# A change to a kernel

A Trainium2 kernel in Tile for eight cores. Each change is traced through the code before it is run; then its result is given, and at the end why.

## The inputs

From the reference program:

~~~python
kernel_name = 'mk_xattn_seq_d2_seqx_r8_6285d1'
~~~

The reference program's inputs, by name, type and shape, before any split over the cores:

~~~text
x: bfloat16 [4, 256, 512]
ctx_4096: bfloat16 [4, 1601, 512]
fside_BxSxS_0: bfloat16 [4, 256, 256]
~~~

## The kernel

This version passes the check below.

~~~python
from concourse import bass, mybir
from concourse.masks import make_identity
F32 = mybir.dt.float32
BF16 = mybir.dt.bfloat16
ACT = mybir.ActivationFunctionType
OP = mybir.AluOpType
BIG = -1.0e30
def input_shard_spec():
    b = (("core_a", "core_b"), None, None)
    return {"x": b, "ctx_4096": b}
def kernel(tc, ins, outs):
    nc = tc.nc
    x, ctx, w = ins["x"], ins["ctx_4096"], ins["fside_BxSxS_0"]
    out = outs[0]
    with (
        tc.sbuf_pool(name="const", bufs=1) as const,
        tc.sbuf_pool(name="work", bufs=2) as work,
    ):
        ident_f = const.tile([128, 128], F32, name="ident_f")
        ident = const.tile([128, 128], BF16, name="ident")
        neg_half = const.tile([128, 128], F32, name="neg_half")
        make_identity(nc, ident_f[:])
        nc.vector.tensor_copy(ident[:], ident_f[:])
        nc.vector.memset(neg_half[:], -0.5)
        c_sb = const.tile([128, 12, 512], BF16, name="c_sb")
        c_tail = const.tile([128, 512], BF16, name="c_tail")
        x_sb = const.tile([128, 2, 512], BF16, name="x_sb")
        w_sb = const.tile([128, 4, 2, 256], BF16, name="w_sb")
        main = ctx[0, 0:1536, :].rearrange("(p k) m -> p k m", k=12)
        nc.sync.dma_start(out=c_tail[0:65, :], in_=ctx[0, 1536:1601, :])
        for j in range(4):
            eng = nc.scalar if j % 2 else nc.sync
            eng.dma_start(out=c_sb[:, 3 * j : 3 * j + 3, :], in_=main[:, 3 * j : 3 * j + 3, :])
        nc.sync.dma_start(out=x_sb[:], in_=x[0].rearrange("(c p) n -> p c n", p=128))
        nc.scalar.dma_start(out=w_sb[:], in_=w.rearrange("b (o p) i -> p b o i", p=128))
        wt = const.tile([128, 4, 2, 256], BF16, name="wt")
        at = const.tile([128, 4, 512], BF16, name="at")
        p_sb = [const.tile([128, 512], BF16, name=f"p{c}") for c in range(2)]
        ks = [(c_sb[:, k, :], 128) for k in range(12)] + [(c_tail[0:65, :], 65)]
        with (
            tc.psum_pool(name="pg", bufs=1) as pg,
            tc.psum_pool(name="pt", bufs=2) as pt,
        ):
            d_sb = const.tile([128, 512], F32, name="d_sb")
            gs = []
            for t in range(4):
                g = pg.tile([128, 512], F32, name=f"g{t}")
                gs.append(g)
                for k, (c, n) in enumerate(ks):
                    nc.tensor.matmul(
                        g[:], c[:, t * 128 : (t + 1) * 128], c, start=(k == 0), stop=(k == 12)
                    )
                nc.vector.tensor_tensor(
                    d_sb[:, t * 128 : (t + 1) * 128], g[:, t * 128 : (t + 1) * 128], ident_f[:], op=OP.mult
                )
            for b in range(4):
                for i in range(2):
                    tp = pt.tile([128, 256], BF16, name="tp")
                    for o in range(2):
                        nc.tensor.transpose(
                            tp[:, o * 128 : (o + 1) * 128], w_sb[:, b, o, i * 128 : (i + 1) * 128], ident[:]
                        )
                    nc.scalar.copy(wt[:, b, i, :], tp[:])
            for t in range(4):
                g = gs[t]
                nc.tensor.matmul(g[:], neg_half[:], d_sb[:], start=False, stop=True, skip_group_check=True)
                m8 = work.tile([128, 8], F32, name="m8")
                r = work.tile([128, 512], BF16, name="r")
                nc.vector.max(out=m8[:], in_=g[:])
                nc.vector.match_replace(out=r[:], in_to_replace=m8[:], in_values=g[:], imm_value=BIG)
                tp = pt.tile([128, 512], BF16, name="tp2")
                for j in range(4):
                    nc.tensor.transpose(
                        tp[:, j * 128 : (j + 1) * 128], r[:, j * 128 : (j + 1) * 128], ident[:]
                    )
                for j in range(4):
                    dst, src = at[:, j, t * 128 : (t + 1) * 128], tp[:, j * 128 : (j + 1) * 128]
                    if j == t:
                        nc.vector.scalar_tensor_tensor(
                            out=dst, in0=src, scalar=BIG / 10, in1=ident[:], op0=OP.is_le, op1=OP.add
                        )
                    else:
                        nc.vector.tensor_scalar(out=dst, in0=src, scalar1=BIG / 10, scalar2=None, op0=OP.is_le)
        mine = const.tile([128, 2, 512], BF16, name="mine")
        every = const.tile([128, 8, 1024], BF16, name="every")
        with tc.psum_pool(name="pp", bufs=1) as pp, tc.psum_pool(name="pz", bufs=1) as pz:
            pts = [[pp.tile([128, 256], F32, name=f"pt{o}{h}") for h in range(2)] for o in range(2)]
            for o in range(2):
                for h in range(2):
                    nc.tensor.matmul(
                        pts[o][h][:], ident[:], x_sb[:, o, h * 256 : (h + 1) * 256], start=True, stop=True
                    )
            for blk in range(8):
                b = blk % 4
                for h in range(2):
                    for o in range(2):
                        xb = work.tile([128, 256], BF16, name="xb")
                        nc.scalar.copy(xb[:], pts[o][h][:])
                        nc.vector.scalar_tensor_tensor(
                            out=p_sb[o][:, h * 256 : (h + 1) * 256], in0=xb[:], scalar=0.01, in1=xb[:],
                            op0=OP.mult, op1=OP.max,
                        )
                zt = work.tile([128, 4, 256], BF16, name="zt")
                for j in range(4):
                    z = pz.tile([128, 256], F32, name=f"z{j}")
                    for i in range(2):
                        nc.tensor.matmul(
                            z[:], p_sb[i][:, j * 128 : (j + 1) * 128], wt[:, b, i, :], start=(i == 0), stop=(i == 1)
                        )
                    nc.vector.tensor_scalar(out=zt[:, j, :], in0=z[:], scalar1=1.0 / 9.0, scalar2=None, op0=OP.mult)
                for h in range(2):
                    for o in range(2):
                        for j in range(4):
                            nc.tensor.matmul(
                                pts[o][h][:],
                                zt[:, j, o * 128 : (o + 1) * 128],
                                at[:, j, h * 256 : (h + 1) * 256],
                                start=False,
                                stop=(j == 3),
                                skip_group_check=True,
                            )
            for o in range(2):
                for h in range(2):
                    nc.vector.tensor_copy(mine[:, o, h * 256 : (h + 1) * 256], pts[o][h][:])
        with tc.collective(replica_groups=[list(range(8))], shared_outs=[every[:]], sems=1) as cc:
            (recv,) = cc.sems
            cc.remote_dma_broadcast_einops(
                every[:], mine[:].rearrange("p o n -> p (o n)"), remote_sem=recv, repeat="R p f -> S p R f"
            )
            cc.wait_inc(recv, 16, acquire=[every[:]])
        for b in range(4):
            nc.sync.dma_start(
                out=out[b].rearrange("(o p) n -> p o n", p=128),
                in_=every[:, 2 * b, :].rearrange("p (o n) -> p o n", o=2),
            )
~~~

## The check

Each version is built for the chip and then run in the instruction-level simulator with its race detector on. The run must end, and the outputs must be finite and agree with the reference within bounds. A version can fail by a data race, a semaphore race, a deadlock, NaN or inf, wrong values, a read of memory that it has not written, or a refusal by the build. The simulator fills memory that was never written with NaN and refuses most reads of bytes that still belong to an earlier tile. Tile gives a tile its slot at its first write; tiles of one tag take their slots in the order in which the code first writes them, while other ready work may be reordered; a deadlock over slots is found when the kernel is built.

## Change 1, to the kernel above

~~~diff
--- before.py
+++ after.py
@@ -1,13 +1,35 @@
+from contextlib import ExitStack
 from concourse import bass, mybir
+from concourse.libnrt import get_dma_mask_from_physical, PhysicalAddress, logical_to_physical_core_id
 from concourse.masks import make_identity
 F32 = mybir.dt.float32
 BF16 = mybir.dt.bfloat16
 ACT = mybir.ActivationFunctionType
 OP = mybir.AluOpType
+POOL = mybir.EngineType.Pool
+SP = mybir.EngineType.SP
+ACTE = mybir.EngineType.Activation
 BIG = -1.0e30
+NODE = 128
 def input_shard_spec():
     b = (("core_a", "core_b"), None, None)
     return {"x": b, "ctx_4096": b}
+def _target(arm, rank):
+    lg = arm.logical
+    dst = lg - lg % 8 + rank
+    phys = logical_to_physical_core_id(dst % NODE, arm.node_id_4 & 1, trn_type="TRN2")
+    pa = PhysicalAddress.from_phys(phys)
+    assert phys // 8 == arm.pa.phys // 8
+    return pa, get_dma_mask_from_physical(arm.pa.phys, phys)
+def _mask_from(arm, src, dst):
+    lg = arm.logical - arm.logical % 8
+    phys = [
+        logical_to_physical_core_id((lg + r) % NODE, arm.node_id_4 & 1, trn_type="TRN2") for r in (src, dst)
+    ]
+    return get_dma_mask_from_physical(*phys)
+def _arms(tc, *engines):
+    for arm in tc.SwitchCoreId(list(engines), n=2 * NODE):
+        yield arm, arm.logical % 8
 def kernel(tc, ins, outs):
     nc = tc.nc
     x, ctx, w = ins["x"], ins["ctx_4096"], ins["fside_BxSxS_0"]
@@ -15,121 +37,149 @@
     with (
         tc.sbuf_pool(name="const", bufs=1) as const,
         tc.sbuf_pool(name="work", bufs=2) as work,
+        tc.psum_pool(name="ps", bufs=1) as ps,
+        ExitStack() as stack,
     ):
+        c_sb = const.tile([128, 12, 512], BF16, name="c_sb")
+        c_tail = const.tile([128, 512], BF16, name="c_tail")
+        x_sb = const.tile([128, 2, 512], BF16, name="x_sb")
+        w_sb = const.tile([128, 4, 2, 256], BF16, name="w_sb")
+        at_own = [const.tile([128, 4, 128], BF16, name=f"at_own{t}") for t in range(2)]
+        at_peer = [const.tile([128, 4, 128], BF16, name=f"at_peer{t}") for t in range(2)]
+        mine = const.tile([128, 2, 256], BF16, name="mine")
+        gat = [const.tile([128, 2, 2, 256], BF16, name=f"gat{b}") for b in range(4)]
+        main = ctx[0, 0:1536, :].rearrange("(p k) m -> p k m", k=12)
+        for j in range(4):
+            eng = nc.scalar if j % 2 else nc.sync
+            eng.dma_start(out=c_sb[:, 3 * j : 3 * j + 3, :], in_=main[:, 3 * j : 3 * j + 3, :])
+        nc.sync.dma_start(out=c_tail[0:65, :], in_=ctx[0, 1536:1601, :])
+        h_sp = nc.sync.partition_id() % 2
+        xr = x[0].rearrange("(c p) n -> p c n", p=128)
+        nc.sync.dma_start(out=x_sb[:, :, 0:256], in_=xr[:, :, bass.ds(h_sp * 256, 256)])
+        nc.sync.dma_start(out=x_sb[:, :, 256:512], in_=xr[:, :, bass.ds(256 - h_sp * 256, 256)])
+        nc.scalar.dma_start(out=w_sb[:], in_=w.rearrange("b (o p) i -> p b o i", p=128))
+        h_pe = nc.tensor.partition_id() % 2
         ident_f = const.tile([128, 128], F32, name="ident_f")
         ident = const.tile([128, 128], BF16, name="ident")
         neg_half = const.tile([128, 128], F32, name="neg_half")
         make_identity(nc, ident_f[:])
         nc.vector.tensor_copy(ident[:], ident_f[:])
         nc.vector.memset(neg_half[:], -0.5)
-        c_sb = const.tile([128, 12, 512], BF16, name="c_sb")
-        c_tail = const.tile([128, 512], BF16, name="c_tail")
-        x_sb = const.tile([128, 2, 512], BF16, name="x_sb")
-        w_sb = const.tile([128, 4, 2, 256], BF16, name="w_sb")
-        main = ctx[0, 0:1536, :].rearrange("(p k) m -> p k m", k=12)
-        nc.sync.dma_start(out=c_tail[0:65, :], in_=ctx[0, 1536:1601, :])
+        cc = stack.enter_context(
+            tc.collective(
+                replica_groups=[list(range(8))],
+                shared_outs=[t[:] for t in at_peer] + [t[:] for t in gat],
+                sems=6,
+            )
+        )
+        a_sems, f_sems = cc.sems[0:2], cc.sems[2:6]
+        banks = [f"bank{i}" for i in range(8)]
+        def psum(i, shape, dt=F32):
+            return ps.tile(shape, dt, name=f"ps{i}", tag=banks[i])
+        ks = [(c_sb[:, k, :], 128) for k in range(12)] + [(c_tail[0:65, :], 65)]
+        g = [psum(t, [128, 512]) for t in range(2)]
+        for k, (c, _) in enumerate(ks):
+            for t in range(2):
+                nc.tensor.matmul(
+                    g[t][:], c[:, bass.ds(h_pe * 256 + t * 128, 128)], c, start=(k == 0), stop=(k == 12)
+                )
+        sq = const.tile([128, 12, 512], F32, name="sq")
+        sqt = const.tile([128, 512], F32, name="sqt")
+        nc.gpsimd.memset(sqt[:], 0.0)
         for j in range(4):
-            eng = nc.scalar if j % 2 else nc.sync
-            eng.dma_start(out=c_sb[:, 3 * j : 3 * j + 3, :], in_=main[:, 3 * j : 3 * j + 3, :])
-        nc.sync.dma_start(out=x_sb[:], in_=x[0].rearrange("(c p) n -> p c n", p=128))
-        nc.scalar.dma_start(out=w_sb[:], in_=w.rearrange("b (o p) i -> p b o i", p=128))
+            nc.scalar.square(sq[:, 3 * j : 3 * j + 3, :], c_sb[:, 3 * j : 3 * j + 3, :])
+        nc.scalar.square(sqt[0:65, :], c_tail[0:65, :])
+        acc = sq[:, 0, :]
+        for k in (1, 3, 4, 6, 7, 9, 10):
+            nc.vector.tensor_tensor(sq[:, 0, :], acc, sq[:, k, :], op=OP.add)
+        for k in (5, 8, 11):
+            nc.gpsimd.tensor_tensor(sq[:, 2, :], sq[:, 2, :], sq[:, k, :], op=OP.add)
+        nc.vector.tensor_tensor(sq[:, 0, :], acc, sqt[:], op=OP.add)
+        nc.vector.tensor_tensor(sq[:, 0, :], acc, sq[:, 2, :], op=OP.add)
+        rp = psum(2, [128, 512])
+        nc.tensor.matmul(rp[:], neg_half[:], acc, start=True, stop=True)
+        r_sb = const.tile([128, 512], F32, name="r_sb")
+        nc.scalar.copy(r_sb[:], rp[:])
         wt = const.tile([128, 4, 2, 256], BF16, name="wt")
-        at = const.tile([128, 4, 512], BF16, name="at")
-        p_sb = [const.tile([128, 512], BF16, name=f"p{c}") for c in range(2)]
-        ks = [(c_sb[:, k, :], 128) for k in range(12)] + [(c_tail[0:65, :], 65)]
-        with (
-            tc.psum_pool(name="pg", bufs=1) as pg,
-            tc.psum_pool(name="pt", bufs=2) as pt,
-        ):
-            d_sb = const.tile([128, 512], F32, name="d_sb")
-            gs = []
+        for b in range(4):
+            tp = psum(3 + b % 2, [128, 2, 256], BF16)
+            for i in range(2):
+                for o in range(2):
+                    nc.tensor.transpose(
+                        tp[:, i, o * 128 : (o + 1) * 128], w_sb[:, b, o, i * 128 : (i + 1) * 128], ident[:]
+                    )
+            nc.scalar.copy(wt[:, b, :, :], tp[:])
+        for t in range(2):
+            s_sb = work.tile([128, 512], F32, name="s_sb")
+            m8 = work.tile([128, 8], F32, name="m8")
+            r = work.tile([128, 512], BF16, name="r")
+            nc.vector.tensor_tensor(s_sb[:], g[t][:], r_sb[:], op=OP.add)
+            nc.vector.max(out=m8[:], in_=s_sb[:])
+            nc.vector.match_replace(out=r[:], in_to_replace=m8[:], in_values=s_sb[:], imm_value=BIG)
+            tp = psum(t, [128, 4, 128], BF16)
+            for j in range(4):
+                off = (h_pe * 256 + j * 128) if j < 2 else (256 - h_pe * 256 + (j - 2) * 128)
+                nc.tensor.transpose(tp[:, j, :], r[:, bass.ds(off, 128)], ident[:])
+            nc.vector.tensor_scalar(out=at_own[t][:], in0=tp[:], scalar1=BIG / 10, scalar2=None, op0=OP.is_le)
+            nc.vector.tensor_tensor(at_own[t][:, t, :], at_own[t][:, t, :], ident[:], op=OP.add)
+            for arm, rank in _arms(tc, POOL):
+                pa, mask = _target(arm, rank ^ 1)
+                cc.remote_dma(
+                    at_peer[t][:], at_own[t][:], remote_sem=a_sems[t], pid=pa.pnc, routing_id=pa.rid,
+                    dma_engine_mask=mask,
+                )
+            cc.wait_inc(a_sems[t], 16, acquire=[at_peer[t][:]])
+        p_sb = const.tile([128, 2, 512], BF16, name="p_sb")
+        pts = [None] * 4
+        def rhs(t, j):
+            return at_own[t][:, j, :] if t < 2 else at_peer[t - 2][:, (j + 2) % 4, :]
+        for blk in range(8):
+            b = blk % 4
+            zt = work.tile([128, 4, 256], BF16, name="zt")
             for t in range(4):
-                g = pg.tile([128, 512], F32, name=f"g{t}")
-                gs.append(g)
-                for k, (c, n) in enumerate(ks):
-                    nc.tensor.matmul(
-                        g[:], c[:, t * 128 : (t + 1) * 128], c, start=(k == 0), stop=(k == 12)
-                    )
-                nc.vector.tensor_tensor(
-                    d_sb[:, t * 128 : (t + 1) * 128], g[:, t * 128 : (t + 1) * 128], ident_f[:], op=OP.mult
+                cols = slice(t * 128, (t + 1) * 128)
+                if blk == 0:
+                    xb = x_sb[:, :, cols]
+                else:
+                    xt = work.tile([128, 2, 128], BF16, name="xb")
+                    nc.scalar.copy(xt[:], pts[t][:])
+                    xb = xt[:]
+                nc.vector.scalar_tensor_tensor(
+                    out=p_sb[:, :, cols], in0=xb, scalar=0.01, in1=xb, op0=OP.mult, op1=OP.max
                 )
-            for b in range(4):
+                z = psum(4 + t, [128, 256])
                 for i in range(2):
-                    tp = pt.tile([128, 256], BF16, name="tp")
+                    nc.tensor.matmul(z[:], p_sb[:, i, cols], wt[:, b, i, :], start=(i == 0), stop=(i == 1))
+                nc.scalar.mul(zt[:, t, :], z[:], 1.0 / 9.0)
+            if blk == 0:
+                for t in range(4):
+                    pts[t] = psum(t, [128, 2, 128])
                     for o in range(2):
-                        nc.tensor.transpose(
-                            tp[:, o * 128 : (o + 1) * 128], w_sb[:, b, o, i * 128 : (i + 1) * 128], ident[:]
+                        nc.tensor.matmul(
+                            pts[t][:, o, :], ident[:], x_sb[:, o, t * 128 : (t + 1) * 128],
+                            start=(o == 0), stop=True, skip_group_check=True,
                         )
-                    nc.scalar.copy(wt[:, b, i, :], tp[:])
-            for t in range(4):
-                g = gs[t]
-                nc.tensor.matmul(g[:], neg_half[:], d_sb[:], start=False, stop=True, skip_group_check=True)
-                m8 = work.tile([128, 8], F32, name="m8")
-                r = work.tile([128, 512], BF16, name="r")
-                nc.vector.max(out=m8[:], in_=g[:])
-                nc.vector.match_replace(out=r[:], in_to_replace=m8[:], in_values=g[:], imm_value=BIG)
-                tp = pt.tile([128, 512], BF16, name="tp2")
-                for j in range(4):
-                    nc.tensor.transpose(
-                        tp[:, j * 128 : (j + 1) * 128], r[:, j * 128 : (j + 1) * 128], ident[:]
-                    )
-                for j in range(4):
-                    dst, src = at[:, j, t * 128 : (t + 1) * 128], tp[:, j * 128 : (j + 1) * 128]
-                    if j == t:
-                        nc.vector.scalar_tensor_tensor(
-                            out=dst, in0=src, scalar=BIG / 10, in1=ident[:], op0=OP.is_le, op1=OP.add
+            for t in range(4 if blk < 7 else 2):
+                for o in range(2):
+                    for j in range(4):
+                        nc.tensor.matmul(
+                            pts[t][:, o, :], zt[:, j, o * 128 : (o + 1) * 128], rhs(t, j),
+                            start=False, stop=(j == 3), skip_group_check=True,
                         )
-                    else:
-                        nc.vector.tensor_scalar(out=dst, in0=src, scalar1=BIG / 10, scalar2=None, op0=OP.is_le)
-        mine = const.tile([128, 2, 512], BF16, name="mine")
-        every = const.tile([128, 8, 1024], BF16, name="every")
-        with tc.psum_pool(name="pp", bufs=1) as pp, tc.psum_pool(name="pz", bufs=1) as pz:
-            pts = [[pp.tile([128, 256], F32, name=f"pt{o}{h}") for h in range(2)] for o in range(2)]
-            for o in range(2):
-                for h in range(2):
-                    nc.tensor.matmul(
-                        pts[o][h][:], ident[:], x_sb[:, o, h * 256 : (h + 1) * 256], start=True, stop=True
-                    )
-            for blk in range(8):
-                b = blk % 4
-                for h in range(2):
-                    for o in range(2):
-                        xb = work.tile([128, 256], BF16, name="xb")
-                        nc.scalar.copy(xb[:], pts[o][h][:])
-                        nc.vector.scalar_tensor_tensor(
-                            out=p_sb[o][:, h * 256 : (h + 1) * 256], in0=xb[:], scalar=0.01, in1=xb[:],
-                            op0=OP.mult, op1=OP.max,
-                        )
-                zt = work.tile([128, 4, 256], BF16, name="zt")
-                for j in range(4):
-                    z = pz.tile([128, 256], F32, name=f"z{j}")
-                    for i in range(2):
-                        nc.tensor.matmul(
-                            z[:], p_sb[i][:, j * 128 : (j + 1) * 128], wt[:, b, i, :], start=(i == 0), stop=(i == 1)
-                        )
-                    nc.vector.tensor_scalar(out=zt[:, j, :], in0=z[:], scalar1=1.0 / 9.0, scalar2=None, op0=OP.mult)
-                for h in range(2):
-                    for o in range(2):
-                        for j in range(4):
-                            nc.tensor.matmul(
-                                pts[o][h][:],
-                                zt[:, j, o * 128 : (o + 1) * 128],
-                                at[:, j, h * 256 : (h + 1) * 256],
-                                start=False,
-                                stop=(j == 3),
-                                skip_group_check=True,
-                            )
-            for o in range(2):
-                for h in range(2):
-                    nc.vector.tensor_copy(mine[:, o, h * 256 : (h + 1) * 256], pts[o][h][:])
-        with tc.collective(replica_groups=[list(range(8))], shared_outs=[every[:]], sems=1) as cc:
-            (recv,) = cc.sems
-            cc.remote_dma_broadcast_einops(
-                every[:], mine[:].rearrange("p o n -> p (o n)"), remote_sem=recv, repeat="R p f -> S p R f"
-            )
-            cc.wait_inc(recv, 16, acquire=[every[:]])
-        for b in range(4):
-            nc.sync.dma_start(
-                out=out[b].rearrange("(o p) n -> p o n", p=128),
-                in_=every[:, 2 * b, :].rearrange("p (o n) -> p o n", o=2),
-            )
+        nc.scalar.copy(mine[:, :, 0:128], pts[0][:])
+        nc.vector.tensor_copy(mine[:, :, 128:256], pts[1][:])
+        for arm, rank in _arms(tc, POOL, SP, ACTE):
+            if rank == 0:
+                for b in range(4):
+                    inc = sum(_mask_from(arm, s, 0).bit_count() for s in (2 * b, 2 * b + 1) if s)
+                    cc.wait_inc(f_sems[b], inc, acquire=[gat[b][:]])
+                for b in range(4):
+                    dst = out[b].rearrange("(o p) (h n) -> p h o n", p=128, h=2)
+                    nc.sync.dma_start(out=dst[:, 0], in_=gat[b][:, 0] if b else mine[:])
+                    nc.scalar.dma_start(out=dst[:, 1], in_=gat[b][:, 1])
+            else:
+                pa, mask = _target(arm, 0)
+                cc.remote_dma(
+                    gat[rank // 2][:, rank % 2], mine[:], remote_sem=f_sems[rank // 2], pid=pa.pnc,
+                    routing_id=pa.rid, dma_engine_mask=mask,
+                )
~~~

### Trace

1. Hunks in order.
- Imports and helpers: `_target` (peer address and engine mask), `_mask_from`, `_arms` over `tc.SwitchCoreId`.
- Pools: one PSUM pool `ps` with tags `bank0`..`bank7`, bufs=1; the collective is entered early with six semaphores and shared outs `at_peer` x2, `gat` x4.
- Loads: `x_sb` is filled by two loads with offsets from `partition_id() % 2`.
- Gram: `g` for two row tiles instead of four; column norms come from `sq`, `sqt`, then `rp` and `r_sb`.
- Weight transposes go to banks 3 and 4.
- Selection: `s_sb`, `m8`, `r`, `at_own[t]`; exchange to `at_peer[t]` on `a_sems[t]`.
- Blocks: `pts` is four [128,2,128] tiles on banks 0-3, `z` sits on banks 4-7, and the last block updates two `pts`.
- End: `mine` is [128,2,256], sent to rank 0 on `f_sems`; rank 0 alone writes `out`.

2. Norms: is each of the 13 chunks counted once? `sq[:, 0, :]` receives 1,3,4,6,7,9,10 on Vector. `sq[:, 2, :]` receives 5,8,11 on GpSimd. Then `sqt` and `sq[:, 2, :]` are added: 0..11 plus the tail. Rows 65..127 of `sqt` are zero from `nc.gpsimd.memset(sqt[:], 0.0)`, and `square(sqt[0:65, :], ...)` comes later in code on the same tile, so the write-write dependency orders it. No NaN reaches the partition sum. `acc` names the same bytes as the output, with equal element positions, so in-place is exact.

3. Score: `rp = neg_half.T @ acc` gives -0.5 times the norm of column m in every row. The old form added `neg_half @ d_sb` with the diagonal of `g`, the same quantity up to fp32 rounding. The add reads `g[t]` from PSUM and `r_sb` from SBUF, one PSUM input only, as the Trainium skill's PSUM page requires. Could rounding flip the top eight? The inputs are the same and both sums are fp32; only near ties can move, so a small risk remains.

4. Indices with h = 1. `g[t]` takes stationary columns 256 + 128t, global tiles 2 and 3, with moving columns in global order. The transposes use off = 256, 384 for j = 0,1 and 0, 128 for j = 2,3. So `at_own[t][:, j, :]` has rows in local block j and columns in local block t. The identity goes on j == t, the true diagonal. With h = 0 the offsets are 0,128,256,384. `x_sb` for h = 1 loads 256..511 first, then 0..255, the same local order.

5. Peer order: the peer's index 0,1 is its own half, which is local block 2,3 here. `at_peer[t - 2][:, (j + 2) % 4, :]` gives for j = 0 the peer's index 2 (this core's own block 0) and for j = 3 the peer's index 1 (local 3). The column block t = 2,3 is the peer's 0,1. Correct.

6. PSUM slots. bank0: `g[0]`, `tp` of t=0, `pts[0]`. bank1: likewise for 1. bank2: `rp`, `pts[2]`. bank3: weight `tp` b=0,2, then `pts[3]`. bank4: weight `tp` b=1,3, then z0 of blocks 0..7. banks 5-7: z1..z3. Is any slot requested while its holder waits on the requester? `tp` on bank0 needs `r`, whose `s_sb` is the last reader of `g[0]`. `pts[0]` needs the `tensor_scalar` into `at_own[0]`, which does not need `pts`. Block 0's `z` needs `x_sb` and `wt` only. Each later `z` is freed by `nc.scalar.mul`. `pts` stays to the end and nothing later asks for banks 0-3. No cycle.

7. Written bits. For `pts[t]`, o=0 has start=True and clears the whole bank's bits, then sets columns 0-127. o=1 has start=False and meets clear bits at 128-255, so it overwrites. Is o=0 first? Both are TensorE writes to one bank in code order, and matmuls complete in program order. If reordered, o=1's columns would keep data with their bits cleared, and block 0's update would overwrite the seed. Tile keeps queue order between two TensorE instructions on one bank of a tensor, which closes it. Later updates all use start=False and find set bits. `g[0]` and `g[1]` interleave over k in different banks, each with its own start at k == 0.

8. Blocks. Block 0: `xb` is `x_sb`; leaky value into `p_sb[:, :, cols]`; z = p.T @ wt; `zt` scaled by 1/9; then the seed, then 4 x 2 x 4 updates. Block 3: `xt` copies `pts[t]` after block 2's updates, and `p_sb` columns are rewritten after block 2's z reads; both are tile dependencies. Block 7: `zt` needs all four t and gets them from block 6's four updates; only `pts[0]` and `pts[1]` are updated, and only those go to `mine`. `zt` and `xt` rotate in two slots with ordinary releases. The `scalar_tensor_tensor` inputs are the same SBUF slice, so the quadrant hang on the Vector page does not apply.

9. Legality. Transposes of bf16 into bf16 PSUM tiles have 128 elements per run, even and aligned. `tp` [128,4,128] bf16 is 1 KiB, `z` is 1 KiB, `g` is 2 KiB: each within one bank. GpSimd touches `sq` and `sqt` in SBUF. Register offsets on PE operands use PE's own `partition_id`, and SP's on its loads. SBUF growth is about 26 KiB for `sq` and `sqt`, with `every` (16 KiB) removed; far from the limit.

10. Exchange. Each core sends `at_own[0]`, waits `a_sems[0]`, sends `at_own[1]`, waits `a_sems[1]`. Both peers send before waiting in each round, so no circular wait in this order. Each semaphore has one sender. Is 16 the right count? The final code counts `_mask_from(...).bit_count()` per sender, so the pair's mask must have 16 bits. The old 16 was for eight senders in a broadcast, so it does not settle this. The mask function is not printed; whether a core pair gets all 16 engines cannot be computed here. The writer used variable counts where distances vary and a constant for the neighbour, which is coherent with a full mask for the pair. A smaller mask would hang.

11. Final gather. On rank 0, `f_sems[0]` counts source 1 only, because `if s` drops source 0; `f_sems[1]` counts sources 2 and 3, and so on. Each wait is for the full total of both senders, so no partial sum can pass it. `gat[0][:, 0]` is never written, and the store for b=0 uses `mine[:]` there. Senders write `gat[rank // 2][:, rank % 2]`: rank 5 gives `gat[2][:, 1]`, global half 1. The store view `(h n)` with h=2 matches. `mine` for rank 0 is half 0.

12. Other ranks never write `out`, whereas before every core did. Whether the output of each core is compared is not printed. If it were, ranks 1-7 would show unwritten memory. The input sharding names no output sharding, so one replica may well be what is read.

13. Overwrite risk at remote destinations: `at_peer` and `gat` are const tiles with one remote writer per slice and no earlier local use, and the collective that names them as shared is entered before any send. No reader precedes `acquire`.

14. Weighing: the arithmetic, layout and PSUM state close. The riskiest new access is the read of `at_peer` in `rhs`, closed by `cc.wait_inc(a_sems[t], 16, acquire=[at_peer[t][:]])` provided the pair mask has 16 bits. What remains is that mask count and the rank-0-only output. The forecast is that the version passes, with a hang as the next likeliest result.

Verdict before the run: it passes the check (chance of passing: 72 in 100).

### Result

The version passed the check.

## Why change 1 passed

A near version read memory that it had not written, or went out of bounds:

~~~text
concourse.bass_interp.WorkerFailure: Worker process crashed during simulation: 2 (exit code 1), 3 (exit code 1), 4 (exit code 1), 5 (exit code 1), 6 (exit code 1), 7 (exit code 1), 8 (exit code 1)
Worker 2 raised RuntimeError: Attempt to read data for sbuf tensor gat0_112 (id: 15) accessed memory that's uninitialized
(The other workers' errors are in this exception's `raised`, and on stderr.)
~~~

From that version to this one:

~~~diff
--- before.py
+++ after.py
@@ -8,4 +8,6 @@
 OP = mybir.AluOpType
 POOL = mybir.EngineType.Pool
+SP = mybir.EngineType.SP
+ACTE = mybir.EngineType.Activation
 BIG = -1.0e30
 NODE = 128
@@ -26,6 +28,6 @@
     ]
     return get_dma_mask_from_physical(*phys)
-def _arms(tc):
-    for arm in tc.SwitchCoreId([POOL], n=2 * NODE):
+def _arms(tc, *engines):
+    for arm in tc.SwitchCoreId(list(engines), n=2 * NODE):
         yield arm, arm.logical % 8
 def kernel(tc, ins, outs):
@@ -121,5 +123,5 @@
             nc.vector.tensor_scalar(out=at_own[t][:], in0=tp[:], scalar1=BIG / 10, scalar2=None, op0=OP.is_le)
             nc.vector.tensor_tensor(at_own[t][:, t, :], at_own[t][:, t, :], ident[:], op=OP.add)
-            for arm, rank in _arms(tc):
+            for arm, rank in _arms(tc, POOL):
                 pa, mask = _target(arm, rank ^ 1)
                 cc.remote_dma(
@@ -167,9 +169,13 @@
         nc.scalar.copy(mine[:, :, 0:128], pts[0][:])
         nc.vector.tensor_copy(mine[:, :, 128:256], pts[1][:])
-        for arm, rank in _arms(tc):
+        for arm, rank in _arms(tc, POOL, SP, ACTE):
             if rank == 0:
                 for b in range(4):
                     inc = sum(_mask_from(arm, s, 0).bit_count() for s in (2 * b, 2 * b + 1) if s)
                     cc.wait_inc(f_sems[b], inc, acquire=[gat[b][:]])
+                for b in range(4):
+                    dst = out[b].rearrange("(o p) (h n) -> p h o n", p=128, h=2)
+                    nc.sync.dma_start(out=dst[:, 0], in_=gat[b][:, 0] if b else mine[:])
+                    nc.scalar.dma_start(out=dst[:, 1], in_=gat[b][:, 1])
             else:
                 pa, mask = _target(arm, 0)
@@ -178,10 +184,2 @@
                     routing_id=pa.rid, dma_engine_mask=mask,
                 )
-        for b in range(4):
-            dst = out[b].rearrange("(o p) (h n) -> p h o n", p=128, h=2)
-            if b == 0:
-                nc.sync.dma_start(out=dst[:, 0], in_=mine[:])
-                nc.scalar.dma_start(out=dst[:, 1], in_=gat[0][:, 1])
-            else:
-                for hh in range(2):
-                    (nc.sync if hh else nc.scalar).dma_start(out=dst[:, hh], in_=gat[b][:, hh])
~~~

The place most easily broken is the read of `gat` for the output. Every sender outside rank 0 aims at rank 0 through `_target(arm, 0)`, so `gat` receives bytes only there. The passing version puts the stores inside `if rank == 0:`, and `_arms(tc, POOL, SP, ACTE)` brings the two engines that issue them into the switch. In that arm `cc.wait_inc(f_sems[b], inc, acquire=[gat[b][:]])` holds this core's later reads of each `gat[b]` until the count has come. `gat[0][:, 0]` has no sender, so `if s` drops source 0, and the b = 0 store takes `mine[:]` instead.

The near version stored after the switch, on all cores, with `in_=gat[0][:, 1]`. Seven workers, 2 to 8, failed, and the printed error says that worker 2 read `gat0_112` uninitialized. Worker 1, likely rank 0, is not in the list. The other workers' messages are not printed; the same cause is likely.

The deciding rule comes from the message together with the code: a core's DMA store may read only bytes that something wrote in its own memory, and a buffer that only the sends to rank 0 fill, like `gat` here, may be stored only there. The padding at the join supplies a count, never data.

On a chip. No chip run of this version is shown, and a pass in the simulator leaves that open.

The trace in hindsight. The forecast was right. Step 11 came nearest: it matched senders, counts and stores on rank 0. Step 12 saw that the other ranks never write `out`, but did not say that their `gat` is unwritten, which is what the placement guards.

Step 10 is false in "waits `a_sems[0]`, sends `at_own[1]`" and "Both peers send before waiting": `cc.wait_inc` executes nothing by default and holds no send here; later accesses of `at_peer[t]` wait. It also rested on a guess that the pair's mask has 16 bits. The pass settles in the simulator that 16 is met, that storing from rank 0 alone satisfies the check, and that the norm's rounding in step 3 stays within bounds.

To carry over. When a gather changes from all cores to one root, check that every later read of the gathered buffer sits in the root's arm, with that arm's count and the issuing engines in the switch.
